# A change to a kernel

A Trainium2 kernel in raw Bass. Each change is traced through the code before it is run; then its result is given, and at the end why.

## The inputs

From the reference program:

~~~python
kernel_name = 'mk_macaron_d1_jaxref_r4_a65c74'
~~~

The reference program's inputs, by name, type and shape:

~~~text
L0_attn_x: float32 [8, 1024, 256]
L0_attn_gamma_h: float32 [256]
L0_attn_wq_h: float32 [256, 512]
L0_attn_wkv_h: float32 [256, 1024]
L0_attn_wo_h: float32 [512, 256]
L0_attn_ln_g: float32 [256]
L0_attn_ln_b: float32 [256]
L0_attn_wqkv_l: float32 [256, 1536]
L0_attn_wo_l: float32 [512, 256]
L0_attn_rt_q: float32 [256]
L0_attn_rt_kv: float32 [256]
L0_ffn_router_w: float32 [256, 8]
L0_ffn_router_b: float32 [8]
L0_ffn_W1: float32 [8, 256, 128]
L0_ffn_b1: float32 [8, 128]
L0_ffn_W2: float32 [8, 128, 256]
L0_ffn_b2: float32 [8, 256]
~~~

## The kernel

This version passes the check below. Parts that the changes do not touch are left out, as marked.

~~~python
import itertools
from contextlib import ExitStack
import numpy as np
import concourse.bass as bass
from concourse import mybir
F32 = mybir.dt.float32
F32R = mybir.dt.float32r
BF16 = mybir.dt.bfloat16
U8 = mybir.dt.uint8
U32 = mybir.dt.uint32
I32 = mybir.dt.int32
ALU = mybir.AluOpType
# ... lines 13 to 25 left out
BATCH = ((0, 2), (2, 5), (5, 8))
BLK = 256
def build(nc, x_in, gamma_h, wq_h, wkv_h, wo_h, ln_g, ln_b, wqkv, wo_l, rt_q, rt_kv,
          router_w, router_b, w1, b1, w2, b2, out):
    pe, act, dve, pool, sp = nc.tensor, nc.scalar, nc.vector, nc.gpsimd, nc.sync
    ROWS, N, D = x_in.shape
    E, _, FF = w1.shape
# ... lines 33 to 41 left out
    BT = BLK // P
    STRIDE = [(r1 - r0) * N + BLK for r0, r1 in BATCH]
    LEAST = [2 * (r1 - r0) * N // BLK for r0, r1 in BATCH]
    BLOCKS = [n + E - 1 for n in LEAST]
    SPARE = [E * n for n in STRIDE]
    FIRST = [0, BLOCKS[0], BLOCKS[0] + BLOCKS[1]]
    STEPS = sum(BLOCKS)
    MAXM = 2 * T * max(r1 - r0 for r0, r1 in BATCH)
    MAXB, MAXI = max(BLOCKS), max(r1 - r0 for r0, r1 in BATCH) * N // BLK
# ... lines 51 to 55 left out
    with ctx:
# ... lines 57 to 150 left out
        e_row = sb("e_row", [P, len(BATCH), E])
# ... lines 152 to 180 left out
        xin = [sb(f"xin{i}", [P, BT, D]) for i in range(4)]
# ... lines 182 to 185 left out
        block_e = [sb(f"block_e{n}", [P, MAXB], I32) for n in range(len(BATCH))]
        block_row = [sb(f"block_row{n}", [P, MAXB], I32) for n in range(len(BATCH))]
        pad_row = [sb(f"pad_row{n}", [P, E], I32) for n in range(len(BATCH))]
        st_off = top[0]
        wqkv_st = at("wqkv_st", [P, C, 3 * INNER], F32, st_off)
        hf = [sb(f"hf{i}", [P, BLK]) for i in range(NH)]
        yout = [sb(f"yout{i}", [P, BT, D]) for i in range(4)]
# ... lines 193 to 197 left out
        xb = [at(f"xb{i}", [P, T, D], F32, off) for i, off in enumerate((xt_off, xt_off + T * D * 4, y_off, yr_off + T * (D + 1) * 4))]
        zeros = at("zeros", [P, BT, D], F32, xt_off + 4 * TG * D * 4)
        assert 4 * TG * D + BT * D <= 2 * C * PADDED
        xh = [at(f"xh{i}", [P, C, BLK], F32, x1_off + (T * D + i * C * BLK) * 4) for i in range(3)]
        b2_st = at("b2_st", [E, D], F32, x1_off + (T * D + 3 * C * BLK) * 4)
# ... lines 203 to 210 left out
        lg_2, lrank_2, l2nd_2, place_1 = (at(name, [P, TG, E], F32, junk_off + 2 * TG * E * E * 2 + i * TG * E * 4)
                                          for i, name in enumerate(("lg_2", "lrank_2", "l2nd_2", "place_1")))
# ... lines 213 to 218 left out
        made_d = [nc.dram_tensor(f"made_d{n}", [BLOCKS[n] * BLK, D], F32, kind="Internal").ap() for n in range(len(BATCH))]
        spots_d = [nc.dram_tensor(f"spots_d{n}", [SPARE[n], D], F32, kind="Internal").ap() for n in range(len(BATCH))]
# ... lines 221 to 228 left out
        s_const, s_small, s_late, s_wld = sem("const"), sem("small_ld"), sem("late_ld"), [sem(f"w_ld{i}") for i in range(5)]
# ... lines 230 to 234 left out
        s_ax, s_lq, s_ra, s_exa, s_pos, s_tab, s_zero = sem("xa_turned"), sem("logits_left"), sem("route_a"), sem("exp2_a"), sem("spots"), sem("table"), sem("pads")
# ... lines 236 to 266 left out
        ROW_AT = (0, 6, 12, 18, 26, 33, 41, 49)
        SHARES = ROW_AT[-1] + 9
        def row_at(tau, after):
            return [r for r, t in enumerate(ROW_AT) if t + after == tau]
        def step_at(tau):
            return [tau - STEP0] if 0 <= tau - STEP0 < STEPS else []
        def batch_of(s_):
            return sum(s_ >= f for f in FIRST) - 1
        def batch_of_row(r):
            return [n for n, (r0, r1) in enumerate(BATCH) if r0 <= r < r1][0]
        def last_of_batch(r):
            return r == BATCH[batch_of_row(r)][1] - 1
        ROW0 = STEP0 + FIRST[2] + 1
        def at_ticks(*after):
            return {ROW0 + d: tuple(i for i, e in enumerate(after) if e == d) for d in after}
# ... lines 282 to 290 left out
        def tick_jobs(tau):
            jobs = [("aT", r, i) for i in range(4) for r in row_at(tau, 4 + i // 2)]
            jobs += [("alq", r, i) for r in row_at(tau, 6) for i in range(2)]
            jobs += [("alg", r, 0) for r in row_at(tau, 7)]
            jobs += [("apos", r, 0) for r in row_at(tau, 9)]
# ... lines 296 to 383 left out
                for job in ffn_jobs(k, s, GROUPS - 1):
                    job_no[job] = len(job_no)
        def jbank(job):
            return 6 + job_no[job] % 2
        job_in_order = list(job_no)
        def left(job):
            kind, x, i = job
            if kind == "aT":
                return s_ax, 4 * x + i + 1
            if kind == "alq":
                return s_lq, 2 * x + i + 1
            if kind == "alg":
                return s_ra, NA * x + 1
            if kind == "apos":
                return s_pos, NPOS * x + 2
            if kind == "T":
                return s_xlo, 2 * x + i + 1
            if kind == "lg":
                return s_rt, NR * x + 2
            if kind == "gt":
                return s_gT, x + 1
            if kind == "bias":
                return s_ba, 2 * x + i + 1
            if kind == "zt":
                return s_xlf, 4 * x + i + 1
            if kind == "qkv":
                return s_qkv, 25 * x + i + 1
            if kind == "srow":
                return s_srow, 4 * x + i + 1
            if kind == "ga":
                return s_hin, 2 * x + i + 1
            if kind == "hp":
                return s_hp, 6 * x + i + 1
            return (s_ho, ST * (x // 10) + x % 10 - T + 1) if heavy_tile(x) else (s_x2, light_before(x + 1))
        def qkv_at(i):
            g, k = (0, i) if i < 13 else (1, i - 13)
            if k < 8:
                return g, 1 - k // 4, k % 4
            return g, 2, k - 8 + 5 * g
        def qkv_with(kind, n):
            if kind < 2:
                return (8, 21)[n] if kind == 0 else (4, 17)[n]
            return 9 + n if n < 5 else 17 + n
        NR = 17
        NA, NPOS, NTAB = 11, 6, 17
        NHOME = 4
        NRK = 1 + 2 * (4 * T - 2) + 2
        TILES = 10 * ROWS
        def light_before(n):
            return n // 10 * T + min(n % 10, T)
        def rank_count(b, r, t, half):
            n = 1
            for rr in range(2):
                for tt in range(T):
                    n += (tt > 0) + (tt < T - 1)
                    if (rr, tt, 0) == (r, t, half):
                        return b * NRK + n
                    n += 2
                    if (rr, tt, 1) == (r, t, half):
                        return b * NRK + n
                n += 1
        CONST = 22
        NADD = 2
        def sent(engine, n):
            for r in range(*BATCH[n]):
                engine.wait_ge(s_sc[r % 4], 32 * T * (r // 4 + 1))
        def made(engine, n):
            end = FIRST[n] + BLOCKS[n]
            for i in range(4):
                engine.wait_ge(s_bst[i], 16 * ((end - 1 - i) // 4 + 1))
        def sp_program():
            x_v = x_in.rearrange("b (t p) d -> b p t d", p=P)
            out_v = out.rearrange("b (t p) d -> b p t d", p=P)
            x2_v = [x.rearrange("(t p) d -> p t d", p=P) for x in x2_d]
            def half(v, k):
                return v[k // 2][:, (k % 2) * TG:(k % 2 + 1) * TG, :]
            def row_load(r):
# ... lines 461 to 478 stand in the diff
                sp.dma_start(xin[s_ % 4][:, :, :], spots_d[n][bass.ds(row, BLK), :].rearrange("(p s) d -> p s d", s=BT)).then_inc(s_bld[s_ % 4], 16)
            def block_store(s_):
                n = batch_of(s_)
                row = (s_ - FIRST[n]) * BLK
                sp.wait_ge(s_by, s_ + 1)
                sp.dma_start(made_d[n][row:row + BLK, :].rearrange("(p s) d -> p s d", s=BT), yout[s_ % 4][:, :, :]).then_inc(s_bst[s_ % 4], 16)
            def ffn_load(k):
                if k >= 3:
                    sp.wait_ge(s_st[k % 3], 16 * (k // 3))
                else:
                    sp.wait_ge(s_ast[0 if k < 2 else 1], 16 * (ROWS // 2))
                sp.wait_ge(s_hadd, 16 * ST * (k // 2 + 1))
                sp.dma_start(xbs(k)[:, :, :], half(x2_v, k)).then_inc(s_ld[k % 3], 16)
            def ffn_store(k):
                sp.wait_ge(s_acc, 4 * E * (k + 1))
                sp.wait_ge(s_ba, 2 * (k + 1))
                sp.dma_start(half(out_v, k), xbs(k)[:, :, :]).then_inc(s_st[k % 3], 16)
            sp.dma_start(xb[0][:, 0:TG, :], x_v[0][:, 0:TG, :]).then_inc(s_xa0, 16)
            sp.dma_start(xb[0][:, TG:T, :], x_v[0][:, TG:T, :]).then_inc(s_xa[0], 16)
            sp.dma_start(rw_st[:, :, :], router_w.rearrange("(c p) n -> p c n", p=P)).then_inc(s_wld[0], 16)
            row_load(1)
            sp.dma_start(w1_st[:, 0, :, :], w1.rearrange("e (c p) f -> p c e f", p=P)[:, 0]).then_inc(s_wld[1], 16)
            sp.dma_start(w1_st[:, 1, :, :], w1.rearrange("e (c p) f -> p c e f", p=P)[:, 1]).then_inc(s_wld[2], 16)
            sp.dma_start(w2_st[:, :, :], w2.rearrange("e p n -> p e n")).then_inc(s_wld[3], 16)
# ... lines 503 to 519 stand in the diff
                    sp.dma_start(b2_all[:, :, :].rearrange("p e n -> p (e n)"), b2.rearrange("(a e) n -> a (e n)", a=1).broadcast_to([P, E * D])).then_inc(s_b2all, 16)
                if tau == 18:
                    sp.wait_ge(s_wlo, 6)
                    sp.dma_start(w1_d, w1_s[:, :, :, :, :].rearrange("p e w c f -> p (e w c f)").bitcast(F32)).then_inc(s_wst, 16)
                    for n in range(2):
                        sp.dma_start(w2_d[n], w2_s[n][:, :, :].rearrange("p e n -> p (e n)").bitcast(F32)).then_inc(s_wst, 16)
                    sp.dma_start(b2_d, b2_s[:, :].bitcast(F32)).then_inc(s_wst, 16)
                if tau == 74:
                    attn_load(0, x_v)
                if tau == 100:
                    sp.dma_start(wqh_s[:, :, :], wq_h.rearrange("(c p) n -> p c n", p=P)).then_inc(s_late, 16)
                    sp.dma_start(wol_s[:, :, :], wo_l.rearrange("(c p) n -> p c n", p=P)).then_inc(s_late, 16)
                if tau == 106:
                    sp.dma_start(wkvh_s[:, :, :], wkv_h.rearrange("(c p) n -> p c n", p=P)).then_inc(s_late, 16)
                    sp.dma_start(woh_s[:, :, :], wo_h.rearrange("(c p) n -> p c n", p=P)).then_inc(s_late, 16)
            sp.wait_ge(s_bh, STEPS)
            attn_load(1, x_v)
            def selected_load(b, r):
                sp.wait_ge(s_sct[r], 16 * T * (b + 1))
                if r == 0 and b > 0:
                    sp.wait_ge(s_pv, 40 * b)
                sp.dma_start(hrow[r][:, :, :], hs_d[r][0:NSEL, :].rearrange("(s p) d -> p s d", p=P)).then_inc(s_hld[r], 16)
            for b in range(ROWS + 1):
                if b > 0:
                    sp.wait_ge(s_x2, T * b)
                    sp.dma_start(x2_v[b - 1], x1[(b - 1) % 2][:, :, :]).then_inc(s_ast[(b - 1) % 2], 16)
                    if b + 1 < ROWS:
                        attn_load(b + 1, x_v)
                if b < ROWS:
                    selected_load(b, 0)
                    selected_load(b, 1)
                if b == ROWS - 1:
                    ffn_load(0)
                    ffn_load(1)
                    sp.wait_ge(s_wst, 16 * 4)
                    sp.dma_start(w1_2[:, :, :, :, :].rearrange("p e w c f -> p (e w c f)").bitcast(F32), w1_d).then_inc(s_wback, 16)
                    for n in range(2):
                        sp.dma_start(w2_2[n][:, :, :].rearrange("p e n -> p (e n)").bitcast(F32), w2_d[n]).then_inc(s_wback, 16)
                if b == ROWS:
                    sp.wait_ge(s_pv, 40 * (ROWS - 1) + LIGHT)
                    sp.dma_start(b2_2[:, :].bitcast(F32), b2_d).then_inc(s_b2back, 16)
                    ffn_load(2)
            for k in range(GROUPS):
                ffn_store(k)
                if k + 3 < GROUPS:
                    ffn_load(k + 3)
            for i in range(3):
                sp.wait_ge(s_st[i], 16 * ((GROUPS - 1 - i) // 3 + 1))
        def attn_load(b, x_v):
            if b >= 2:
                sp.wait_ge(s_ast[b % 2], 16 * (b // 2))
            sp.dma_start(x1[b % 2][:, :, :], x_v[b]).then_inc(s_ald[b % 2], 16)
        def value(engine, where, least, most):
            return nc.values_load(where, engines=[engine.engine], min_val=least, max_val=most,
                                  skip_runtime_bounds_check_because="the table is made from counts of tokens, which bound it")
        def pe_program():
            def mm3(o, w, x, start, stop):
                pe.matmul(o, w[0], x[0], start=start, stop=False)
                pe.matmul(o, w[1], x[0], start=False, stop=False)
                return pe.matmul(o, w[0], x[1], start=False, stop=stop)
            def claim(job):
                if job_no[job] >= 2:
                    pe.wait_ge(*left(job_in_order[job_no[job] - 2]))
                return jbank(job)
            def ffn_turn(k, pr):
                pe.wait_ge(s_norm[0], 2 * k + pr + 1)
                tb = claim(("T", k, pr))
                tp = view(tb, "p (c n) -> p c n", c=C)
                for j in range(2):
                    for c in range(C):
                        ins = pe.transpose(tp[:, c, j * P:(j + 1) * P], y_t_2[:, 2 * pr + j, c * P:(c + 1) * P], ident[:, :])
                ins.then_inc(s_full)
            def ffn_logits(k):
                pe.wait_ge(s_xlo, 2 * k + 2)
                tb = claim(("lg", k, 0))
                lgp = bank[tb][:, 0:TG * 2 * E].rearrange("p (t w e) -> p t w e", w=2, e=E)
                for j in range(TG):
                    col = HALO + (k % 2) * NG + j * P
# ... lines 598 to 685 left out
            def block_turn(s_):
# ... lines 687 to 690 left out
                for j in range(BT):
# ... lines 692 to 694 left out
            def block_hidden(s_):
# ... lines 696 to 699 left out
                for c in range(C):
                    ins = pe.matmul(bank[2 + s_ % 2][:, 0:BLK], w1_now[s_ % 2][:, c, :], xh[s_ % 3][:, c, :], start=(c == 0), stop=(c == C - 1))
                ins.then_inc(s_bh)
                n = batch_of(s_)
                if s_ == FIRST[n]:
                    pe.wait_ge(s_tab, NTAB * (n + 1))
                if s_ == 0:
                    pe.wait_ge(s_wld[3], 16)
                e_pe[s_] = value(pe, block_e[n][0:1, s_ - FIRST[n]:s_ - FIRST[n] + 1], 0, E - 1)
            e_pe = {}
            def block_out(s_):
                w = w2_st[:, bass.ds(e_pe[s_], 1), :].rearrange("p a n -> p (a n)")
# ... lines 712 to 714 left out
                for j in range(BT):
# ... lines 716 to 860 left out
            pe.wait_ge(s_const, CONST)
            for tau in range(TICKS):
                todo = tick_jobs(tau)
                for s_ in step_at(tau):
                    block_turn(s_)
                for s_ in step_at(tau - 3):
                    block_out(s_)
                for s_ in step_at(tau - 1):
# ... lines 869 to 889 left out
        def act_program():
# ... lines 891 to 956 left out
                    act.wait_ge(s_full, job_no["alq", r - 1, i // 2] + 1)
                act.activation(xa[i // 2][:, :, i % 2 * 2 * P:(i % 2 + 1) * 2 * P], view(jbank(job), "p (c n) -> p c n", c=C), ACT.Copy).then_inc(s_ax)
            def row_logits(r, h):
                job = ("alq", r, h)
                act.wait_ge(s_full, job_no[job] + 1)
                if r >= 1:
                    act.wait_ge(s_full, job_no["alg", r - 1, 0] + 1)
                act.activation(lgT[h][:, :], bank[jbank(job)][0:E, :], ACT.Copy).then_inc(s_lq)
            def block_x(s_):
                act.wait_ge(s_bT, s_ + 1)
                if s_ >= 3:
                    act.wait_ge(s_bh, s_ - 2)
                act.activation(xh[s_ % 3][:, :, :], view(s_ % 2, "p (c n) -> p c n", c=C), ACT.Copy).then_inc(s_bx)
            def w1_copy(s_):
                n = batch_of(s_)
                if s_ == FIRST[n]:
                    act.wait_ge(s_tab, NTAB * (n + 1))
                if s_ == 0:
                    act.wait_ge(s_wld[1], 16)
                    act.wait_ge(s_wld[2], 16)
                    act.wait_ge(s_wlo, 6 + 3 * C)
                e_act[s_] = value(act, block_e[n][0:1, s_ - FIRST[n]:s_ - FIRST[n] + 1], 0, E - 1)
                if s_ >= 2:
                    act.wait_ge(s_bh, s_ - 1)
                act.activation(w1_now[s_ % 2][:, :, :], w1_st[:, :, bass.ds(e_act[s_], 1), :].rearrange("p c a f -> p c (a f)"), ACT.Copy).then_inc(s_w1c)
            def block_gelu(s_):
                act.wait_ge(s_bh, s_ + 1)
                if s_ >= NH:
                    act.wait_ge(s_bo, s_ - NH + 1)
                act.activation(hf[s_ % NH][:, :], bank[2 + s_ % 2][:, 0:BLK], ACT.Gelu, bias=b1_s[:, bass.ds(e_act[s_], 1)]).then_inc(s_bge)
            e_act = {}
            def attn_y(p, q):
                b, g = divmod(p, 2)
                if q == 0:
                    act.wait_ge(s_rstd[1], p + 1)
                    act.wait_ge(s_comb, NADD * (T * b + (g + 1) * TG))
                    if b > 0:
                        act.wait_ge(s_yr, T * b)
                        act.wait_ge(s_dot, 2 * T * b)
                ins = act.activation(y_row[:, g * TG + q, :], x1[b % 2][:, g * TG + q, :], ACT.Identity,
                                     bias=stat[1]["nm"][:, q:q + 1], scale=stat[1]["rs"][:, q:q + 1])
                if q == TG - 1:
                    ins.then_inc(s_norm[1])
            def attn_z(p, q):
                b, g = divmod(p, 2)
                if q == 0:
                    act.wait_ge(s_rstd[2], p + 1)
                    act.wait_ge(s_norm[1], p + 1)
                    act.wait_ge(s_comb, NADD * (T * b + (g + 1) * TG))
                    if b > 0:
                        act.wait_ge(s_full, job_no["zt", b - 1, 3] + 1)
                ins = act.activation(z_row[:, g * TG + q, :], y_row[:, g * TG + q, :], ACT.Identity,
                                     bias=stat[2]["nm"][:, q:q + 1], scale=stat[2]["rs"][:, q:q + 1])
                if q % 2:
                    ins.then_inc(s_norm[2])
            def attn_yr(b, t):
                if t == 0:
                    act.wait_ge(s_dot, 2 * T * (b + 1))
                    act.wait_ge(s_rn, 5 * 2 * (b + 1))
                    if b > 0:
                        for r in range(2):
                            act.wait_ge(s_sct[r], 16 * T * b)
                act.activation(yr[:, t, 0:D], y_row[:, t, :], ACT.Copy, scale=rn[:, t // TG, t % TG:t % TG + 1]).then_inc(s_yr)
            def evac(kind, x, i):
                job = (kind, x, i)
                if kind == "op" and not heavy_tile(x) or kind in ("lg", "alg", "apos"):
                    return
                if kind == "T":
                    ffn_hi(x, i)
                    return
                if kind == "aT":
                    row_turned(x, i)
                    return
                if kind == "alq":
                    row_logits(x, i)
                    return
                act.wait_ge(s_full, job_no[job] + 1)
                pv = bank[jbank(job)]
# ... lines 1035 to 1041 stand in the diff
                    col = HALO + i * 2 * P
                    for c in range(C):
                        act.activation(xt[0][:, c, col:col + 2 * P], tp[:, c, :], ACT.Identity, bias=lnb_s[:, c:c + 1], scale=lng_s[:, c:c + 1])
                        ins = act.activation(xf_t[i % 2][:, c, :], tp[:, c, :], ACT.Identity, bias=lnb_s[:, c:c + 1], scale=lng_s[:, c:c + 1])
                    ins.then_inc(s_xlf)
                elif kind == "qkv":
                    if x == 0 and i == 0:
                        act.wait_ge(s_bh, STEPS)
                        act.wait_ge(s_wst, 16 * 4)
                    g, kk, n = qkv_at(i)
                    if kk == 0:
                        ins = act.activation(qT[:, n, g * NG:(g + 1) * NG], pv[:, :], ACT.Copy, scale=DH ** -0.5)
                    elif kk == 1:
                        ins = act.activation(kT[:, n, HALO + g * NG:HALO + (g + 1) * NG], pv[:, :], ACT.Copy)
                    else:
                        ins = act.activation(V[:, n, :], pv[:, :], ACT.Copy)
                    ins.then_inc(s_qkv)
                elif kind == "srow":
                    if x == 0 and i == 0:
                        act.wait_ge(s_by, STEPS)
                    if x > 0 and i == 0:
                        act.wait_ge(s_rk, NRK * x)
                    act.activation(srow[:, i // 2, (i % 2) * 512:(i % 2 + 1) * 512], pv[:, :], ACT.Copy).then_inc(s_srow)
                elif kind == "ga":
                    if x > 0:
                        act.wait_ge(s_full, job_no["hp", x - 1, 5] + 1)
                    for c in range(C):
                        ins = act.activation(hin[i][:, c, :], pv[:, c * NSEL:(c + 1) * NSEL], ACT.Copy, scale=gam_s[:, c:c + 1])
                    ins.then_inc(s_hin)
                elif kind == "hp":
                    if i < 4:
                        dst = hq if i < 2 else hk
                        act.activation(dst[:, 2 * (i % 2):2 * (i % 2) + 2, :], view(jbank(job), "p (j n) -> p j n", j=2), ACT.Copy,
                                       scale=DH ** -0.5 if i < 2 else 1.0).then_inc(s_hp)
                    else:
                        if i == 4:
                            act.wait_ge(s_tok, x + 1)
                        act.activation(hv[:, i - 4, :], pv[:, :], ACT.Copy).then_inc(s_hp)
                else:
                    n = x % 10 - T
                    if n == 0 and x >= 10:
                        act.wait_ge(s_hadd, 16 * ST * (x // 10))
                    act.activation(ho[:, n, :], pv[:, 0:D], ACT.Copy).then_inc(s_ho)
            def exps(j):
                n, hp = tile_at(j)
                if j >= 4:
                    act.wait_ge(s_rden, j - 3)
                light = n % 10 < T
                if not light:
                    act.wait_ge(s_tp, j - NP + 1)
                for h in range(2):
                    g = 2 * j + h
                    act.wait_ge(s_nm, g + 1)
                    src = prob[j % NP][:, h, :] if light else bank[g % NS][:, 0:KEYS]
                    act.activation(prob[j % NP][:, h, :], src, ACT.Exp, bias=nmax[:, j % 4, h:h + 1], scale=-1.0 if light else 1.0,
                                   accum_out=den[:, j % 4, h:h + 1]).then_inc(s_soft)
            def turned(j):
                if j % 2:
                    return
                act.wait_ge(s_tp, j + 1)
                if j >= 2:
                    act.wait_ge(s_pv, j - 1)
                act.activation(probT[j % 2][:, :, :], view(3 + j % 2, "p (a n) -> p a n", a=4), ACT.Copy).then_inc(s_pt[0])
            def values_left(n):
                act.wait_ge(s_pv, 40 * (n // 10) + 4 * (n % 10) + HP)
                if n >= 1:
                    act.wait_ge(s_full, job_no["op", n - 1, 0] + 1)
                act.activation(oT_s[:, :, :], view(5, "p (c n) -> p c n", c=HC), ACT.Copy).then_inc(s_oT)
            act.dma_start(rb_s[:, :], router_b.rearrange("(a n) -> a n", a=1).broadcast_to([P, E]), allow_slow_non_contiguous=True).then_inc(s_small, 16)
            act.dma_start(b1_s[:, :], b1.rearrange("e f -> f e"), allow_slow_non_contiguous=True).then_inc(s_small, 16)
            act.dma_start(b2_st[:, :], b2).then_inc(s_small, 16)
            act.dma_start(gam_s[:, :], gamma_h.rearrange("(c p) -> p c", p=P), allow_slow_non_contiguous=True).then_inc(s_small, 16)
            act.dma_start(lng_s[:, :], ln_g.rearrange("(c p) -> p c", p=P), allow_slow_non_contiguous=True).then_inc(s_small, 16)
            act.dma_start(lnb_s[:, :], ln_b.rearrange("(c p) -> p c", p=P), allow_slow_non_contiguous=True).then_inc(s_small, 16)
            act.dma_start(rt_s[:, 0, :], rt_q.rearrange("(a n) -> a n", a=1).broadcast_to([P, D]), allow_slow_non_contiguous=True).then_inc(s_small, 16)
            act.dma_start(rt_s[:, 1, :], rt_kv.rearrange("(a n) -> a n", a=1).broadcast_to([P, D]), allow_slow_non_contiguous=True).then_inc(s_small, 16)
            act.wait_ge(s_const, CONST)
            for tau in range(TICKS):
                for s_ in step_at(tau - 2):
                    block_gelu(s_)
                for s_ in step_at(tau):
                    w1_copy(s_)
                    block_x(s_)
                for r in row_at(tau, 2):
                    row_rstd(r)
                for h in range(2):
                    for r in row_at(tau, 3 + h):
# ... lines 1129 to 1175 left out
        def dve_program():
# ... lines 1177 to 1250 left out
            def row_spots(r):
                n = NPOS * r
                b = batch_of_row(r)
                job = ("apos", r, 0)
                so_far = e_row[:, b, :] if r == BATCH[b][0] else run[:, :]
# ... lines 1256 to 1260 left out
                if r == BATCH[b][0] and b > 0:
                    dve.wait_ge(s_tab, NTAB * b)
# ... lines 1263 to 1270 left out
            def batch_table(b):
                n, nb, ni = NTAB * b, BLOCKS[b], (STRIDE[b] - BLK) // BLK
                dve.wait_ge(s_pos, NPOS * BATCH[b][1])
                if b > 0:
                    dve.wait_ge(s_tab, n)
                dve.tensor_tensor(count[:, :], run[:, :], e_row[:, b, :], ALU.subtract).then_inc(s_tab)
                dve.tensor_copy(pad_row[b][:, :], run[:, :]).then_inc(s_tab)
                dve.wait_ge(s_tab, n + 1)
                dve.tensor_tensor(over[:, :, 0:ni], count[:, :].unsqueeze(2).broadcast_to([P, E, ni]), i_blk[:, 0:ni].unsqueeze(1).broadcast_to([P, E, ni]), ALU.is_gt).then_inc(s_tab)
                dve.wait_ge(s_tab, n + 3)
                dve.tensor_reduce(need[:, :], over[:, :, 0:ni], AX_X, ALU.add).then_inc(s_tab)
                dve.wait_ge(s_tab, n + 4)
                dve.tensor_tensor(shut[:, :, :], need[:, :].unsqueeze(1).broadcast_to([P, E, E]), lower_e[:, :, :], ALU.mult).then_inc(s_tab)
                dve.wait_ge(s_tab, n + 5)
                dve.tensor_reduce(ahead[:, :], shut[:, :, :], AX_X, ALU.add).then_inc(s_tab)
                dve.wait_ge(s_tab, n + 6)
                dve.tensor_tensor(until[:, :], ahead[:, :], need[:, :], ALU.add).then_inc(s_tab)
                dve.scalar_tensor_tensor(out=base_f[:, 0:E], in0=ahead[:, :], scalar=-float(BLK), in1=e_row[:, b, :], op0=ALU.mult, op1=ALU.add).then_inc(s_tab)
                dve.memset(base_f[:, E:E + 1], float(SPARE[b] - BLK * LEAST[b])).then_inc(s_tab)
                dve.wait_ge(s_tab, n + 9)
                dve.tensor_tensor(jump[:, :], base_f[:, 1:E + 1], base_f[:, 0:E], ALU.subtract).then_inc(s_tab)
                dve.tensor_tensor(passed[:, 0:nb, :], i_row[:, 0:nb].unsqueeze(2).broadcast_to([P, nb, E]), until[:, :].unsqueeze(1).broadcast_to([P, nb, E]), ALU.is_ge).then_inc(s_tab)
                dve.wait_ge(s_tab, n + 11)
                dve.tensor_tensor(jumps[:, 0:nb, :], passed[:, 0:nb, :], jump[:, :].unsqueeze(1).broadcast_to([P, nb, E]), ALU.mult).then_inc(s_tab)
                dve.wait_ge(s_tab, n + 12)
                dve.tensor_reduce(block_f[:, 1, 0:nb], jumps[:, 0:nb, :], AX_X, ALU.add).then_inc(s_tab)
                dve.tensor_reduce(block_f[:, 0, 0:nb], passed[:, 0:nb, 0:E - 1], AX_X, ALU.add).then_inc(s_tab)
                dve.wait_ge(s_tab, n + 14)
                dve.tensor_copy(block_e[b][:, 0:nb], block_f[:, 0, 0:nb]).then_inc(s_tab)
                dve.scalar_tensor_tensor(out=block_f[:, 1, 0:nb], in0=block_f[:, 1, 0:nb], scalar=base_f[:, 0:1], in1=i_blk[:, 0:nb], op0=ALU.add, op1=ALU.add).then_inc(s_tab)
                dve.wait_ge(s_tab, n + 16)
                dve.scalar_tensor_tensor(out=block_row[b][:, 0:nb], in0=passed[:, 0:nb, E - 1], scalar=0.5, in1=block_f[:, 1, 0:nb], op0=ALU.is_lt, op1=ALU.mult).then_inc(s_tab)
            def batch_homes(b):
                n = NHOME * b
                k0, k1 = BATCH[b]
                m = (k1 - k0) * 2 * T
                v = spot_f[:, k0:k1, :, :].rearrange("p k c t -> p (k c t)")
                dve.wait_ge(s_tab, NTAB * (b + 1))
# ... lines 1309 to 1318 left out
            def block_left(s_):
                n = batch_of(s_)
                if s_ == FIRST[n]:
                    dve.wait_ge(s_tab, NTAB * (n + 1))
                if s_ == 0:
                    dve.wait_ge(s_b2all, 16)
                e = value(dve, block_e[n][0:1, s_ - FIRST[n]:s_ - FIRST[n] + 1], 0, E - 1)
# ... lines 1326 to 1328 left out
                dve.tensor_tensor(yout[s_ % 4][:, :, :], view(4 + s_ % 2, "p (t n) -> p t n", t=BT),
                                  b2_all[:, bass.ds(e, 1), :].broadcast_to([P, BT, D]), ALU.add).then_inc(s_by)
# ... lines 1331 to 1537 left out
            dve.wait_ge(s_const, CONST)
            for tau in range(TICKS):
                for s_ in step_at(tau - 4):
                    block_left(s_)
                for h in range(2):
                    for r in row_at(tau, h):
# ... lines 1544 to 1546 left out
                for r in row_at(tau, 10):
                    row_spots(r)
                    if last_of_batch(r):
                        batch_table(batch_of_row(r))
                for r in row_at(tau, 8):
                    row_route(r)
                for r in row_at(tau, 2):
                    row_shift(r)
                for r in row_at(tau, 12):
                    if last_of_batch(r):
                        batch_homes(batch_of_row(r))
# ... lines 1558 to 1577 left out
            made(dve, len(BATCH) - 1)
# ... lines 1579 to 1612 left out
        def pool_program():
# ... lines 1614 to 1656 left out
            def send(r, i):
# ... lines 1658 to 1661 left out
                pool.indirect_dma_start(spots_d[batch_of_row(r)], bass.IndirectOffsetOnAxis(spot[:, r, c, t:t + 1], 0), xb[r % 4][:, t, :], None).then_inc(s_sc[r % 4], 16)
# ... lines 1663 to 1667 left out
            def fetch(b, i):
                t, c = divmod(i, 2)
                n = batch_of_row(b)
                if i == 0:
                    pool.wait_ge(s_home, NHOME * (n + 1))
                    made(pool, n)
                    if b > 0:
                        pool.wait_ge(s_yr, T * b)
                        pool.wait_ge(s_dot, 2 * T * b)
                        pool.wait_ge(s_norm[2], 4 * b)
                        pool.wait_ge(s_full, job_no["zt", b - 1, 3] + 1)
                    else:
                        pool.wait_ge(s_wlo, 6 + 3 * C)
                part = (y_row, z_row)[c]
                pool.indirect_dma_start(part[:, t, :], None, made_d[n], bass.IndirectOffsetOnAxis(home[:, b, c, t:t + 1], 0)).then_inc(s_got[i], 16)
            def xl_lo(b, i):
                job = ("zt", b, i)
                pool.wait_ge(*left(job))
                col = HALO + i * 2 * P
                pool.tensor_tensor(xt[1][:, :, col:col + 2 * P], xf_t[i % 2][:, :, :], xt[0][:, :, col:col + 2 * P].bitcast(F32), ALU.subtract).then_inc(s_xll)
            def scatter(b, r, t):
                pool.wait_ge(s_place, 2 * b + r + 1)
                pool.wait_ge(s_yr, T * b + t + 1)
                if b > 0:
                    pool.wait_ge(s_hld[r], 16 * b)
                if b + t + r == 0:
                    pool.wait_ge(s_num, 1)
                pool.indirect_dma_start(hs_d[r], bass.IndirectOffsetOnAxis(place[:, b % 2, r, t:t + 1], 0), yr[:, t, :], None).then_inc(s_sct[r], 16)
            def heavy_add(b, kk):
                pool.wait_ge(s_ho, ST * (b + 1))
                pool.wait_ge(s_tok, b + 1)
                pool.wait_ge(s_ast[b % 2], 16 * (b // 2 + 1))
                if b + kk > 0:
                    pool.wait_ge(s_hadd, 16 * (ST * b + kk))
                pool.indirect_dma_start(x2_d[b], bass.IndirectOffsetOnAxis(token[:, b, kk:kk + 1], 0), ho[:, kk, :], None, compute_op=ALU.add).then_inc(s_hadd, 16)
            def prob_norm(j):
                pool.wait_ge(s_rden, j + 1)
                pool.tensor_tensor(prob[j % NP][:, :, :], prob[j % NP][:, :, :], rden[:, j % 4, :].unsqueeze(2).broadcast_to([P, 2, KEYS]), ALU.mult).then_inc(s_pn)
            n = 0
            pool.memset(ones[:], 1.0).then_inc(s_const)
            pool.memset(b2_s[:].bitcast(F32), 0.0).then_inc(s_const)
            pool.memset(ident[:], 0.0).then_inc(s_const)
            pool.memset(later[:], 0.0).then_inc(s_const)
            pool.memset(not_later[:], 1.0).then_inc(s_const)
            pool.memset(lower_e[:], 1.0).then_inc(s_const)
            pool.memset(minus_half, -0.5).then_inc(s_const)
            pool.memset(euler, float(np.e)).then_inc(s_const)
            pool.memset(mask[:], 0.0).then_inc(s_const)
            pool.memset(eps_a[:], LN_EPS)
            pool.iota(token_i[:, :], pattern=[[P, T]], base=0, channel_multiplier=1).then_inc(s_const)
            pool.iota(block_e[0][:, :], pattern=[[1, MAXB]], base=0, channel_multiplier=0)
            pool.iota(block_e[1][:, :], pattern=[[BLK, MAXB]], base=0, channel_multiplier=0)
            for n_ in range(len(BATCH)):
                pool.iota(block_row[n_][:, 0:E], pattern=[[STRIDE[n_], E]], base=0, channel_multiplier=0)
            for part in chosen:
                pool.memset(part[:], 0.0)
            pool.memset(zeros[:], 0.0).then_inc(s_const)
            pool.wait_ge(s_const, 11)
            pool.tensor_copy(i_row[:, :], block_e[0][:, :]).then_inc(s_const)
            pool.tensor_copy(i_blk[:, :], block_e[1][:, :]).then_inc(s_const)
            for n_ in range(len(BATCH)):
                ins = pool.tensor_copy(e_row[:, n_, :], block_row[n_][:, 0:E])
            ins.then_inc(s_const)
            pool.wait_ge(s_const, 14)
            pool.affine_select(out=ident[:, :], in_=ident[:, :], compare_op=ALU.not_equal, fill=1.0, base=0, pattern=[[-1, P]], channel_multiplier=1).then_inc(s_const)
            pool.affine_select(out=later[:, :], in_=later[:, :], compare_op=ALU.is_ge, fill=1.0, base=0, pattern=[[-1, P]], channel_multiplier=1).then_inc(s_const)
            pool.affine_select(out=not_later[:, :], in_=not_later[:, :], compare_op=ALU.is_ge, fill=0.0, base=0, pattern=[[-1, P]], channel_multiplier=1).then_inc(s_const)
            pool.affine_select(out=lower_e[:, :, :], in_=lower_e[:, :, :], compare_op=ALU.is_ge, fill=0.0, base=-1, pattern=[[1, E], [-1, E]], channel_multiplier=0).then_inc(s_const)
            pool.wait_ge(s_const, 18)
            pool.memset(mask[0:WIN, :, 3 * WIN:KEYS], MASKED).then_inc(s_const)
            pool.wait_ge(s_const, 19)
            pool.memset(mask[0:WIN, 0, 0:WIN], MASKED).then_inc(s_const)
            pool.wait_ge(s_const, 20)
            pool.memset(mask[WIN:P, :, 0:WIN], MASKED).then_inc(s_const)
            pool.wait_ge(s_const, 21)
            pool.memset(mask[WIN:P, 2, 3 * WIN:KEYS], MASKED).then_inc(s_const)
            pool.wait_ge(s_const, CONST)
            for tau in range(TICKS):
                for i in range(2 * T):
                    for r in row_at(tau, 11 + i // 3):
# ... lines 1748 to 1754 stand in the diff
                    ins.then_inc(s_xhalo)
                for i in GOT0.get(tau, ()):
                    fetch(0, i)
                    pause(2 * T * ROWS + i)
                for q in STAT10.get(tau, ()):
                    if q % TG == TG - 1:
                        rstd(1, q // TG, q // TG)
                for q in STAT20.get(tau, ()):
                    if q % TG == TG - 1:
                        rstd(2, q // TG, 2 * (q // TG))
                        row_norm(q // TG)
                for i in ZT0.get(tau - 1, ()):
                    xl_lo(0, i)
            pool.wait_ge(s_bh, STEPS)
            pool.tensor_copy(yr[:, :, D], token_i[:, :]).then_inc(s_num)
            pool.wait_ge(s_wst, 16 * 4)
            pool.memset(kT[:, :, 0:HALO], 0.0).then_inc(s_halo)
            pool.memset(kT[:, :, HALO + N:PADDED], 0.0).then_inc(s_halo)
            for u in slots():
                if is_item(u - 1):
                    prob_norm(u - 1)
                for b, kk in due(u, hadd_slot, ST):
                    heavy_add(b, kk)
                if u == TAIL + 5:
                    pool.wait_ge(s_pv, 40 * (ROWS - 1) + 32)
                    pool.memset(gT_2[:].bitcast(F32), 0.0).then_inc(s_gz)
                if u == LAST + 18:
                    rstd(0, 0, 0)
                if u == LAST + 26:
                    exp2nd(0)
                if u in EARLY.values():
                    ffn_hl((u - SLOTS * ROWS) // 2)
                for b, i in due(u, got_slot, 2 * T):
                    if b > 0:
                        fetch(b, i)
                for b, i in due(u, scatter_slot, 2 * T):
                    scatter(b, i // T, i % T)
                for b, q in due(u, stat1_slot, T):
                    if b > 0 and q % TG == TG - 1:
                        p = 2 * b + q // TG
                        rstd(1, p, p)
                for b, q in due(u, stat2_slot, T):
                    if b > 0 and q % TG == TG - 1:
                        p = 2 * b + q // TG
                        rstd(2, p, 2 * p)
                        row_norm(p)
                for b, i in due(u - 1, zt_slot, 4):
                    if b > 0:
                        xl_lo(b, i)
            for k in range(GROUPS):
                ffn_group(k, GROUPS - 1)
        pe_program()
        act_program()
        dve_program()
        pool_program()
        sp_program()
        nc.all_engine_barrier()
_INS = ["L0_attn_x", "L0_attn_gamma_h", "L0_attn_wq_h", "L0_attn_wkv_h", "L0_attn_wo_h", "L0_attn_ln_g", "L0_attn_ln_b",
        "L0_attn_wqkv_l", "L0_attn_wo_l", "L0_attn_rt_q", "L0_attn_rt_kv", "L0_ffn_router_w", "L0_ffn_router_b",
        "L0_ffn_W1", "L0_ffn_b1", "L0_ffn_W2", "L0_ffn_b2"]
def kernel(**inputs):
    import concourse.bacc as bacc
    from concourse.bass_utils import run_bass_kernel_spmd
    nc = bacc.Bacc("TRN2", target_bir_lowering=False, num_devices=1)
    arrays, args = {}, []
    for name in _INS:
        a = np.ascontiguousarray(inputs[name])
        arrays[f"in_{name}"] = a
        args.append(nc.dram_tensor(f"in_{name}", a.shape, mybir.dt.from_np(a.dtype), kind="ExternalInput").ap())
    shape = arrays["in_L0_attn_x"].shape
    args.append(nc.dram_tensor("out_0", shape, F32, kind="ExternalOutput").ap())
    build(nc, *args)
    r = run_bass_kernel_spmd(nc, [arrays], core_ids=[0])
    return r.results[0]["out_0"]
~~~

## The check

Each version is built for the chip and then run in the instruction-level simulator with its race detector on. The run must end, and the outputs must be finite and agree with the reference within bounds. A version can fail by a data race, a semaphore race, a deadlock, NaN or inf, wrong values, a read of memory that it has not written, or a refusal by the build. The simulator fills memory that was never written with NaN and refuses most reads of bytes that still belong to an earlier tile.

## Change 1, to the kernel above

~~~diff
--- before.py
+++ after.py
@@ -461,18 +461,11 @@
                 if r >= 4:
                     sp.wait_ge(s_sc[r % 4], 32 * T * (r // 4))
                 sp.dma_start(xb[r % 4][:, :, :], x_v[r]).then_inc(s_xa[r % 4], 16)
-            def pads(n, i):
-                if n == 0 and i == 0:
-                    sp.wait_ge(s_const, CONST)
-                sp.wait_ge(s_tab, NTAB * (n + 1))
-                for e in range(E // 2 * i, E // 2 * (i + 1)):
-                    row = value(sp, pad_row[n][0:1, e:e + 1], 0, SPARE[n] - BLK)
-                    sp.dma_start(spots_d[n][bass.ds(row, BLK), :].rearrange("(p s) d -> p s d", s=BT), zeros[:, :, :]).then_inc(s_zero, 16)
             def block_load(s_):
                 n = batch_of(s_)
                 if s_ == FIRST[n]:
+                    sp.wait_ge(s_tab, NTAB * (n + 1))
                     sent(sp, n)
-                    sp.wait_ge(s_zero, 16 * E * (n + 1))
                 if s_ >= 4:
                     sp.wait_ge(s_bT, s_ - 3)
                 row = value(sp, block_row[n][0:1, s_ - FIRST[n]:s_ - FIRST[n] + 1], 0, SPARE[n] - BLK)
@@ -503,17 +496,13 @@
             row_load(2)
             row_load(3)
             for tau in range(TICKS):
+                for s_ in step_at(tau + 3):
+                    block_load(s_)
                 for s_ in step_at(tau - 5):
                     block_store(s_)
-                for s_ in step_at(tau + 3):
-                    block_load(s_)
                 for r in row_at(tau + 5, 0):
                     if r >= 4:
                         row_load(r)
-                for i in range(2):
-                    for r in row_at(tau, 12 + i):
-                        if last_of_batch(r):
-                            pads(batch_of_row(r), i)
                 if tau == 8:
                     sp.dma_start(wqkv_st[:, :, :], wqkv.rearrange("(c p) n -> p c n", p=P)).then_inc(s_wld[4], 16)
                 if tau == 10:
@@ -1035,7 +1024,6 @@
                 if kind == "zt":
                     if x == 0 and i == 0:
                         sent(act, len(BATCH) - 1)
-                        act.wait_ge(s_zero, 16 * E * len(BATCH))
                     if 4 * x + i > 1:
                         act.wait_ge(s_xll, 4 * x + i - 1)
                     tp = view(jbank(job), "p (c n) -> p c n", c=C)
@@ -1748,7 +1736,6 @@
                         send(r, i)
                 if tau == ROW0 - 2:
                     sent(pool, len(BATCH) - 1)
-                    pool.wait_ge(s_zero, 16 * E * len(BATCH))
                     for part in xt:
                         pool.memset(part[:, :, 0:HALO].bitcast(F32), 0.0)
                         ins = pool.memset(part[:, :, HALO + N:PADDED].bitcast(F32), 0.0)
~~~

### Trace

1. Hunks in order.
   - Hunk 1a removes `pads(n, i)`: E DMAs per batch from `zeros` into `spots_d[n]` at `pad_row[n]`, each incrementing `s_zero` by 16, plus SP waits on `s_const` and `s_tab`.
   - Hunk 1b changes `block_load`: at a batch's first step it waits on `s_tab` and `sent`, no longer on `s_zero`.
   - Hunk 2 issues `block_load` before `block_store` in a tick and removes the two `pads` calls at ticks 12 and 13 after a batch's last row.
   - Hunk 3 removes the ACT wait on `s_zero` before the first "zt" evacuation.
   - Hunk 4 removes the Pool wait on `s_zero` before the `xt` halo memsets.

2. Waits of the removed block. `s_zero` was incremented only in `pads` among the printed lines. Its printed waits stood in `block_load`, `evac` and `pool_program`, and all three are gone. No printed wait is left asking for an increment that cannot come.

3. Does SP now read `block_row` too early? Its final writer is the last instruction of `batch_table`, which carries the batch's last increment. Counting increments: count 1, pad copy 2, over 3, need 4, shut 5, ahead 6, until 7, base_f 8, memset 9, jump 10, passed 11, jumps 12, two reduces 13 and 14, block_e 15, block_f 16, block_row 17. `NTAB = 17` matches, and `sp.wait_ge(s_tab, NTAB * (n + 1))` means 17, 34 and 51 for the three batches. The value load follows that wait on the same sequencer. The Pool's early iota into `block_row` precedes the const count, and DVE waits `s_const >= CONST` before its ticks. This read is ordered.

4. Does SP need its own `s_const` wait? It protected the read of `zeros`, and that read is gone. The remaining `block_load` gets the constants' order through DVE and `s_tab`. `xin` slots are guarded from step 4 on by `s_bT`: step 4 waits for 1, step 20 for 17, each naming the turn that read the same slot four steps before. That guard is unchanged.

5. Does the reorder close a cycle? In a tick where SP loads step s, the store beside it is step s - 8. The load waits for `s_bT >= s - 3`, which is the turn of s - 4.
   - On PE, the turn of s - 4 comes after `block_out(s - 8)` in the tick before, because the order is turn(t), then out(t - 3).
   - With two banks for the output (`4 + s_ % 2`), `block_out(s - 8)` should need `block_left(s - 10)`. With four `yout` slots, that needs the store of s - 14.
   - SP has already issued stores up to s - 9.

   The exact waits in those bodies are left out, but the slot distances leave five steps of slack. The reorder only moves a store behind one load.

6. The batch boundary is the riskier place for a cycle. The load of `FIRST[n]` waits for the table and the sends. The tables are made at row tick + 10: rows 1, 4 and 7 give ticks 16, 36 and 59. Sends start at row tick + 11. "zt" has four jobs of `2 * P` columns, so N is 1024 and T is 8, and `11 + i // 3` ends at + 16: ticks 22, 42 and 65. The sends depend on loads that SP issues before the tick loop (rows 0 to 3) or at row tick - 5, earlier in its stream. `STEP0` is left out, but the old `block_load` already waited on `sent` and, through `s_zero`, on the table. The new waits are no stronger. No deadlock is found.

7. Which bytes of `spots_d` does `block_load` read? It reads 256 consecutive rows from `row`. Batch 0 has `STRIDE = 2 * 1024 + 256 = 2304` rows for each expert. `send` scatters only real token copies, and `e_row` gives each expert's start, e * 2304. `run` is subtracted by `e_row` to give `count`, so `run` is the row after the expert's last copy. `pad_row` copies `run`, so `pads` wrote the 256 rows from exactly there.

8. A trip by hand: suppose expert 1 has 1000 copies in batch 0. `over` compares 1000 with 0, 256, 512, 768 and 1024 and so on, giving `need = 4`. Its blocks start at 2304, 2560, 2816 and 3072, the last covering 3072 to 3327. Copies fill 2304 to 3303. Rows 3304 to 3327, 24 of them, lie in the load but receive no scatter. The removed DMA began at 3304 and filled them. An expert's tail is complete only when its count is a multiple of 256. Random routing makes that for every expert and all three batches practically impossible.

9. Could another writer fill those rows? `spots_d[n]` is `kind="Internal"`, one tensor per batch. The printed writers are `send` and the removed `pads`; no printed line initialises it. An earlier batch's data cannot serve, since the tensors are separate. The last steps of a batch use `passed[..., E - 1] < 0.5` times the row, which yields row 0 once all experts are passed. That block is written where expert 0 has at least 256 copies, so it does not help the tails.

10. Do the unwritten rows stay harmless? On the arithmetic side, `home` should fetch only real tokens' rows, and hidden columns belong to separate tokens. A token's junk would then stay in its own row of `made_d`. That does not remove the read itself: the load reads memory filled with NaN, and if the rows got past it into `xin`, PE would turn them, ACT would copy them into `xh`, and Gelu would take them. The Trainium skill's TensorE page describes a transpose as a matmul with the identity, `out = in.T @ identity`, in a transpose mode. It does not say whether a NaN row reaches other columns. If it does, NaN would then reach real tokens as well.

11. Of the ACT and Pool waits removed in hunks 3 and 4, the Pool one protected `zeros`, which overlays the `xt` region, from being overwritten while a DMA read it. `zeros` now has no reader. Both engines still call `sent(..., len(BATCH) - 1)`, which covers the last scatters' reads of `xb`. These removals are consistent.

12. Weighing. The semaphore edits and the swap close by counts 17, 34 and 51 and by the slot distances. The fault is the missing fill: the first partially filled expert block makes `block_load` read rows of `spots_d` that nothing has written, independent of schedule. The same event could be reported as NaN on the way, since the fill is NaN. The read of unwritten DRAM comes first, so the forecast is that failure, with NaN the close alternative. A pass would need the simulator to let NaN travel confined to unused rows.

Verdict before the run: it reads memory that it has not written, or goes out of bounds (chance of passing: 10 in 100).

### Result

The version produced NaN or inf.

~~~text
NonfiniteError: spots_d0 has 50432 nan elements, 76.953125%
~~~

## Why change 1 failed

Another version passed the same check. Against the failing version:

~~~diff
--- before.py
+++ after.py
@@ -461,11 +461,18 @@
                 if r >= 4:
                     sp.wait_ge(s_sc[r % 4], 32 * T * (r // 4))
                 sp.dma_start(xb[r % 4][:, :, :], x_v[r]).then_inc(s_xa[r % 4], 16)
+            def pads(n, i):
+                if n == 0 and i == 0:
+                    sp.wait_ge(s_const, CONST)
+                sp.wait_ge(s_tab, NTAB * (n + 1))
+                for e in range(E // 4 * i, E // 4 * (i + 1)):
+                    row = value(sp, pad_row[n][0:1, e:e + 1], 0, SPARE[n] - BLK)
+                    sp.dma_start(spots_d[n][bass.ds(row, BLK), :].rearrange("(p s) d -> p s d", s=BT), zeros[:, :, :]).then_inc(s_zero, 16)
             def block_load(s_):
                 n = batch_of(s_)
                 if s_ == FIRST[n]:
-                    sp.wait_ge(s_tab, NTAB * (n + 1))
                     sent(sp, n)
+                    sp.wait_ge(s_zero, 16 * E * (n + 1))
                 if s_ >= 4:
                     sp.wait_ge(s_bT, s_ - 3)
                 row = value(sp, block_row[n][0:1, s_ - FIRST[n]:s_ - FIRST[n] + 1], 0, SPARE[n] - BLK)
@@ -503,6 +510,9 @@
                 for r in row_at(tau + 5, 0):
                     if r >= 4:
                         row_load(r)
+                for i in range(4):
+                    for r in [r for n, (_, r) in enumerate(BATCH) if ROW_AT[r - 1] + 12 + (i if n else i // 2) == tau]:
+                        pads(batch_of_row(r - 1), i)
                 if tau == 8:
                     sp.dma_start(wqkv_st[:, :, :], wqkv.rearrange("(c p) n -> p c n", p=P)).then_inc(s_wld[4], 16)
                 if tau == 10:
@@ -1024,6 +1034,7 @@
                 if kind == "zt":
                     if x == 0 and i == 0:
                         sent(act, len(BATCH) - 1)
+                        act.wait_ge(s_zero, 16 * E * len(BATCH))
                     if 4 * x + i > 1:
                         act.wait_ge(s_xll, 4 * x + i - 1)
                     tp = view(jbank(job), "p (c n) -> p c n", c=C)
@@ -1736,6 +1747,7 @@
                         send(r, i)
                 if tau == ROW0 - 2:
                     sent(pool, len(BATCH) - 1)
+                    pool.wait_ge(s_zero, 16 * E * len(BATCH))
                     for part in xt:
                         pool.memset(part[:, :, 0:HALO].bitcast(F32), 0.0)
                         ins = pool.memset(part[:, :, HALO + N:PADDED].bitcast(F32), 0.0)
~~~

The read window is 256 consecutive rows: `block_load` takes `spots_d[n][bass.ds(row, BLK), :]` with `BLK = 256`. The message gives 50432 NaN elements as 76.953125%, so the access has 65536 elements. That is 256 rows of 256 columns, with 197 rows NaN and 59 written. Printed, only `send` still writes `spots_d`, and it scatters real copies from each expert's start. An expert's last block is therefore partly unwritten unless its count is a multiple of 256. Here the window held 59 copies. Which expert is not shown, but the tensor is batch 0's.

The removed `pads` filled `BLK` rows from `pad_row`, a copy of `run`, the row after the last copy. The repair's `pads`, called four times over `E // 4` experts, restores E fills per batch. `sp.wait_ge(s_zero, 16 * E * (n + 1))` holds the first load until they land. This cures the read.

The rule, that never-written memory is NaN, comes from the check, and the message shows it applied to DRAM. On a chip (not run) these rows hold whatever HBM held. The code should send junk only to rows no token fetches. Whether a stale NaN crosses columns in the PE transpose is not settled by the Trainium skill, so harm is unclear.

The trace in hindsight. The cause was forecast right, its report was not. Steps 7 and 8 decided it: `pads` covered rows after the last copy, and the block load reads whole 256-row blocks. Step 12 is false in "The read of unwritten DRAM comes first, so the forecast is that failure": the checker reports the same access as `NonfiniteError`, NaN elements in `spots_d0`, the alternative that step had ranked second. The recounted numbers hold, among them 17, 34, 51, ticks 22, 42, 65 and rows 3304 to 3327. Step 10 rested on the left-out body of `block_turn` and on unknown NaN spread, and step 5 partly on left-out waits. The passing version keeps load before store, so the swap of step 5 is settled for the simulator. Step 11's waits return there with the reader of `zeros`.

To carry over. When a change removes a fill of padding rows, compare the rows the remaining writers cover with the full block size that each later load reads, in DRAM as well. Check it with a count that is not a multiple of the block.
